# A change to a kernel

A Trainium2 kernel in raw Bass. Each change is traced through the code before it is run; then its result is given, and at the end why.

## The inputs

The reference program's inputs, by name, type and shape:

~~~text
x: float32 [2, 1024, 2048]
ctx_4096: float32 [2, 2048, 2048]
L0_xattn_x1_scale: float32 [1]
L0_xattn_x1_zp: float32 [1]
L0_xattn_x2_scale: float32 [1]
L0_xattn_x2_zp: float32 [1]
L0_ffn_weight: float32 [2048, 2048]
L0_ffn_bias: float32 [2048]
L0_ffn_centroids: float32 [64, 2048]
L0_ffn_assignments: int32 [2048]
~~~

## The kernel

This version passes the check below. Parts that the changes do not touch are left out, as marked.

~~~python
from contextlib import ExitStack
import concourse.bass as bass
from concourse import mybir
ALU = mybir.AluOpType
ACT = mybir.ActivationFunctionType
AX = mybir.AxisListType
F32 = mybir.dt.float32
F16 = mybir.dt.float16
BF16 = mybir.dt.bfloat16
U8 = mybir.dt.uint8
I32 = mybir.dt.int32
P = 128
EPS = 1e-5
TEMPERATURE = 0.1
THRESHOLD = 0.01
ROUND = 1.5 * 2.0 ** 23
ZMAX = 1792.0
XN_SCALE = 1024.0
SPLIT_TOP = 2.0 ** 14
def bass_xattn_ffn(nc, x, xT, ctx_t, params, w_t, cent_t, bias_t, assign_b, out_t):
    M, D = x.shape
    B, NT, HALVES, _, KH, _ = ctx_t.shape
    NK = HALVES * KH
    MB = M // B
    C = cent_t.shape[2]
    G = 512
    MT = MB // P
    OT = w_t.shape[0]
    GB, GA = MB // G, M // G
    T_ALL = B * NT
    assert B == 2 and NK * P == D and NT * P == D and OT == NT and MT == 8 and GB == 2
    y_dram = nc.dram_tensor("y_spill", (NT, P, M), F32, kind="Internal").ap()
    with ExitStack() as ctx:
        def sb(name, shape, dt):
            return ctx.enter_context(nc.sbuf_tensor(name, shape, dt))
        def sem(name):
            return ctx.enter_context(nc.semaphore(name))
        XY = sb("XY", [P, NT, M], F32)
        XYh = XY[:, :, :].rearrange("p n m -> p (n m)").bitcast(F16).rearrange("p (n m) -> p n m", n=NT)
        R0 = sb("R0", [P, 2 * NK * MB], U8)
        RX = sb("RX", [P, 2 * D * 4], U8)
        xu8 = sb("xu8", [P, D], U8)
        xq = sb("xq", [P, D], F16)
        RC = sb("RC", [P, 2, KH * P * 4], U8)
        cu8 = sb("cu8", [P, 2, KH * P], U8)
        RQ = sb("RQ", [P, 2 * NK * P * 2], U8)
        acc0 = sb("acc0", [P, MB], F32)
        ident = sb("ident", [P, P], F16)
        onesN = sb("onesN", [P, P], F32)
        ones16 = sb("ones16", [P, P], F16)
        par = sb("par", [P, 4], F32)
        cst = sb("cst", [P, 16], F32)
        flag = sb("flag", [P, 1], I32)
        dparts = sb("dparts", [P, 2, 3], BF16)
        dres = sb("dres", [P, 2], F32)
        bnst = sb("bnst", [P, 2, 4, 6], F32)
        mv = sb("mv", [P, 2, 2], F32)
        vst = sb("vst", [P, 2, 6], F32)
        bias_sb = sb("bias_sb", [P, OT], F32)
        wst = sb("wst", [P, 3, 8], F32)
        wbits = sb("wbits", [P, 3, 1], I32)
        rsel = sb("rsel", [P, 2, OT], F32)
        osc = sb("osc", [P, 2, 1], F32)
        ctx_f = [RC[:, h, :].bitcast(F32).rearrange("p (k n) -> p k n", k=KH) for h in range(2)]
        cu = [cu8[:, h, :].rearrange("p (k n) -> p k n", k=KH) for h in range(2)]
        q2 = RQ[:, :].bitcast(F16).rearrange("p (s k n) -> p s k n", s=2, k=NK)
        q1T1 = R0[:, :].bitcast(F16).rearrange("p (k m) -> p k m", k=NK)
        xs = RX[:, :].bitcast(F32).rearrange("p (s d) -> p s d", s=2)
        def q1T(b, k):
            if b == 1:
                return q1T1[:, k, :]
            n, h = NT // 2 + k // 2, k % 2
            return XYh[:, n, 2 * MB + h * MB:2 * MB + (h + 1) * MB]
        lnv = RX[:, :].bitcast(F32).rearrange("p (s m) -> p s m", s=4)
        MR, TT, acc1 = lnv[:, 0, :], [lnv[:, 1, :], lnv[:, 2, :]], lnv[:, 3, :]
        accs = [acc0[:, :], acc1]
        w_f = [RC[:, :, :].rearrange("p s n -> p (s n)").bitcast(F32), R0[:, 0:4 * D].bitcast(F32)]
        w_hi = [R0[:, 4 * D + 4 * D * s:4 * D + 4 * D * s + 2 * D].bitcast(F16).rearrange("p (k o) -> p k o", k=NK)
                for s in range(2)]
        w_lo = [R0[:, 6 * D + 4 * D * s:6 * D + 4 * D * s + 2 * D].bitcast(F16).rearrange("p (k o) -> p k o", k=NK)
                for s in range(2)]
        r0_rest = 12 * D
        c_hi = R0[:, r0_rest:r0_rest + 2 * NK * C].bitcast(F16)
        c_lo = R0[:, r0_rest + 2 * NK * C:r0_rest + 4 * NK * C].bitcast(F16)
        onehot = R0[0:C, r0_rest + 4 * NK * C:r0_rest + 4 * NK * C + 2 * D].bitcast(F16)
        c_f = RQ[:, 0:4 * NK * C].bitcast(F32)
        q_bc = RQ[:, 4 * NK * C:4 * NK * C + 2 * M].bitcast(F16)
        yt = xs
        soft = cu8[:, :, :].rearrange("p s n -> p (s n)").bitcast(F32)
        asg_i = xq[0:C, 0:2 * G].bitcast(I32)
        asg_f, asg_n = acc0[0:C, 0:G], acc0[0:C, G:2 * G]
        t_out = [acc0[:, 0:G], acc0[:, G:2 * G]]
        diag = xq[:, :].rearrange("p (t m) -> p t m", m=P)
        sst = sb("sst", [P, 3, MT], F32)
        qsel = sb("qsel", [P, B * MT], F32)
        hmax = sb("hmax", [P, B, C], F16)
        hall = sb("hall", [P, C], F16)
        csel = sb("csel", [C, 1], F16)
        cidx = sb("cidx", [C, 1], F32)
        cidx_i = sb("cidx_i", [C, 1], I32)
        ps = [ctx.enter_context(nc.psum_tensor(f"ps{i}", [P, G], F32)) for i in range(8)]
        ps_t = [ps[4 + h][:, :].bitcast(F16).rearrange("p (k m) -> p k m", m=P) for h in range(2)]
        (x_in0, x_in1, c_in0, c_in1, par_in, xt_in0, xt_in1, misc_in, asg_in, cent_in, w_in0, w_in1, y_in0, y_in1,
         spilled0, spilled1, stored0, stored1) = [sem(n) for n in (
            "x_in0 x_in1 c_in0 c_in1 par_in xt_in0 xt_in1 misc_in asg_in cent_in w_in0 w_in1 y_in0 y_in1 "
            "spilled0 spilled1 stored0 stored1").split()]
        x_in, c_in, w_in, y_in, stored = [x_in0, x_in1], [c_in0, c_in1], [w_in0, w_in1], [y_in0, y_in1], [stored0, stored1]
        xt_in, spilled = [xt_in0, xt_in1], [spilled0, spilled1]
        consts, const_step, const_ready = [sem(n) for n in "consts const_step const_ready".split()]
        stat_step, var_ready, root_ready, rstd_step, norm_ready, u8_ready, xq_ready, tp_ready, q1_ready = [
            sem(n) for n in "stat_step var_ready root_ready rstd_step norm_ready u8_ready xq_ready tp_ready q1_ready".split()]
        cu8_ready, q2_ready, attn_ready, y_ready, acc_ready = [
            sem(n) for n in "cu8_ready q2_ready attn_ready y_ready acc_ready".split()]
# ... lines 114 to 129 left out
        def place(o, g):
            if isinstance(o, int) and o < 2:
                return 1 + 2 * o + g if g < GB else 3 + 2 * o + g
            return GA * o + g + 1
        INV_S1, INV_S2, S12, NZI1, NZI2, D1, D2, SCRATCH = range(8)
        def wait(eng, s, value):
            if not (isinstance(value, int) and value <= 0):
                eng.wait_ge(s, value)
        def apart(eng, value):
            if not isinstance(value, int):
                eng.sem_inc(waited)
        def col(n):
            return cst[:, n:n + 1]
        block = ctx.enter_context(nc.Block())
        @block.sync
        def _(sp):
            def load_x(t, s):
                wait(sp, u8_ready, t - 1)
                sp.dma_start(xs[:, s, :], x[bass.ts(t, P), :]).then_inc(x_in[s], 16)
            def load_ctx(T):
                for h in range(2):
                    wait(sp, cu8_ready, 2 * T - 1 + h)
                    sp.dma_start(ctx_f[h], ctx_all[T, h]).then_inc(c_in[h], 16)
            ctx_all = ctx_t.rearrange("b n h p k m -> (b n) h p k m")
            xT_v = xT.rearrange("(n p) m -> n p m", p=P)
            def load_xT(b, n, s):
                sp.dma_start(XY[:, n, b * MB:(b + 1) * MB], xT_v[n, :, b * MB:(b + 1) * MB]).then_inc(xt_in[s], 16)
            def spill_y(b, n, s):
                wait(sp, y_ready, (b * NT + n + 1) * GB)
                sp.dma_start(y_dram[n, :, b * MB:(b + 1) * MB], XY[:, n, b * MB:(b + 1) * MB]).then_inc(spilled[s], 16)
            sp.dma_start(par[:, :], params).then_inc(par_in, 16)
            load_x(0, 0)
            load_x(1, 1)
            load_ctx(0)
            load_xT(0, 0, 0)
            load_x(2, 0)
            load_x(3, 1)
            with sp.Fori(2, MT // 2) as j:
                for s in range(2):
                    load_x(2 * j + s, s)
            load_x(MT, 0)
            sp.dma_start(bias_sb[:, :], bias_t).then_inc(misc_in, 16)
            def feed0(i, s, last=False):
                for p in range(2):
                    n = 2 * i + p
                    load_ctx(n + 1)
                    if p == 0 and not last:
                        load_x(MT + i + 1, 1 - s)
                    if not (last and p == 1):
                        load_xT(0, n + 1, 1 - p)
                    spill_y(0, n, p)
            with sp.Fori(0, MT // 2 - 1) as j:
                for s in range(2):
                    feed0(2 * j + s, s)
            feed0(MT - 2, 0)
            feed0(MT - 1, 1, last=True)
            wait(sp, attn_ready, NT * GB)
            load_xT(1, 0, 0)
            def feed1(n, p):
                load_ctx(NT + n + 1)
                load_xT(1, n + 1, 1 - p)
                spill_y(1, n, p)
            with sp.Fori(0, NT // 2 - 1) as i:
                for p in range(2):
                    feed1(2 * i + p, p)
            feed1(NT - 2, 0)
            wait(sp, cu8_ready, 2 * T_ALL)
            sp.dma_start(w_f[0], w_t[0]).then_inc(w_in[0], 16)
            spill_y(1, NT - 1, 1)
            wait(sp, attn_ready, T_ALL * GB)
            sp.dma_start(c_f, cent_t.rearrange("p k c -> p (k c)")).then_inc(cent_in, 16)
            sp.dma_start(w_f[1], w_t[1]).then_inc(w_in[1], 16)
            def load_w(o, s):
                wait(sp, wlo_ready, o - 1)
                sp.dma_start(w_f[s], w_t[o]).then_inc(w_in[s], 16)
            def load_y(o, s):
                sp.dma_start(yt[:, s, :], y_dram[o]).then_inc(y_in[s], 16)
            def store(o, s):
                wait(sp, final_step, 2 * GA * (o + 1))
                sp.dma_start(out_t[o], yt[:, s, :]).then_inc(stored[s], 16)
            wait(sp, lo_ready, T_ALL)
            for s in range(2):
                wait(sp, spilled[s], 16 * T_ALL // 2)
            load_y(0, 0)
            load_y(1, 1)
            load_w(2, 0)
            load_w(3, 1)
            for s in range(2):
                store(s, s)
                wait(sp, stored[s], 16)
                load_y(2 + s, s)
            with sp.Fori(1, OT // 2 - 1) as j:
                for s in range(2):
                    o = 2 * j + s
# ... lines 224 to 228 left out
            for g in range(GA):
                wait(sp, final_step, 2 * (GA * (OT - 1) + g + 1))
                sp.dma_start(out_t[OT - 1, :, g * G:(g + 1) * G], yt[:, 1, g * G:(g + 1) * G]).then_inc(stored[1], 16)
            wait(sp, stored[0], 16 * (OT // 2))
            wait(sp, stored[1], 16 * (OT // 2 - 1 + GA))
        @block.gpsimd
        def _(pool):
            pool.memset(ident[:, :], 0.0).then_inc(consts, 1)
            pool.wait_ge(consts, 1)
            pool.affine_select(out=ident[:, :], in_=ident[:, :], compare_op=ALU.not_equal, fill=1.0,
                               base=0, pattern=[[-1, P]], channel_multiplier=1).then_inc(consts, 1)
            pool.memset(onesN[:, :], 1.0 / D).then_inc(consts, 1)
            pool.memset(ones16[:, :], 1.0).then_inc(consts, 1)
            pool.iota(cidx_i[:, :], pattern=[[0, 1]], base=0, channel_multiplier=1).then_inc(consts, 1)
            pool.wait_ge(consts, 5)
            pool.tensor_copy(cidx[:, :], cidx_i[:, :]).then_inc(consts, 1)
            def over_partitions(o, s):
                wait(pool, wmax_ready, o + 1)
                apart(pool, o)
                pool.partition_all_reduce(wst[:, s, 1:2], wst[:, s, 0:1], P, bass.bass_isa.ReduceOp.max).then_inc(wall_ready, 1)
            over_partitions(0, 0)
            pool.wait_ge(cmax_ready, 1)
            pool.partition_all_reduce(wst[:, 2, 1:2], wst[:, 2, 0:1], P, bass.bass_isa.ReduceOp.max).then_inc(call_ready, 1)
            over_partitions(1, 1)
            pool.wait_ge(consts, 6)
            pool.wait_ge(attn_ready, T_ALL * GB)
            pool.wait_ge(varp_ready, GB)
            for h in range(D // G):
                part = slice(h * G, (h + 1) * G)
                pool.dma_start(asg_i, assign_b[:, part]).then_inc(asg_in, 16)
                pool.wait_ge(asg_in, 16 * (h + 1))
                pool.tensor_copy(asg_f, asg_i).then_inc(onehot_step, 1)
                pool.wait_ge(onehot_step, 5 * h + 1)
                pool.tensor_scalar(asg_n, asg_f, 0.0, float(C), ALU.is_lt, ALU.mult).then_inc(onehot_step, 1)
                pool.wait_ge(onehot_step, 5 * h + 2)
                pool.tensor_tensor(asg_f, asg_f, asg_n, ALU.add).then_inc(onehot_step, 1)
                pool.wait_ge(onehot_step, 5 * h + 3)
                pool.tensor_scalar(asg_f, asg_f, 0.0, float(C - 1), ALU.max, ALU.min).then_inc(onehot_step, 1)
                pool.wait_ge(onehot_step, 5 * h + 4)
                pool.tensor_scalar(onehot[:, part], asg_f, cidx[:, 0:1], None, ALU.is_equal).then_inc(onehot_step, 1)
                pool.wait_ge(onehot_step, 5 * h + 5)
            with pool.Fori(1, OT // 2) as j:
                for s in range(2):
                    over_partitions(2 * j + s, s)
        @block.scalar
        def _(act):
            def root(t, s):
                wait(act, var_ready, t + 1)
                act.activation(vst[:, s, 1:2], vst[:, s, 0:1], ACT.Sqrt).then_inc(root_ready, 1)
            def to_u8(t, s):
                wait(act, norm_ready, t + 1)
                wait(act, xq_ready, t)
                act.activation(xu8[:, :], xs[:, s, :], ACT.Identity, bias=par[:, 1:2]).then_inc(u8_ready, 1)
            def place_q1T(b, t, m):
                for h in range(2):
                    wait(act, tp_ready, 2 * t + h + 1)
                    apart(act, m)
                    if b == 0:
                        dst = XYh[:, NT // 2 + 4 * h:NT // 2 + 4 * h + 4, 2 * MB:4 * MB].rearrange(
                            "p n (h m) -> p n h m", h=2)[:, :, :, bass.ts(m, P)]
                        src = ps_t[h].rearrange("p (n h) m -> p n h m", h=2)
                    else:
                        dst, src = q1T1[:, 8 * h:8 * h + 8, bass.ts(m, P)], ps_t[h]
                    act.activation(dst, src, ACT.Copy).then_inc(q1_ready, 1)
            def dequant_ctx(T, p):
                for h in range(2):
                    wait(act, cu8_ready, 2 * T + h + 1)
                    if h == 0:
                        wait(act, attn_ready, (T - 1) * GB)
                    act.activation(q2[:, p, KH * h:KH * (h + 1), :], cu[h], ACT.Identity, bias=col(NZI2)).then_inc(q2_ready, 1)
            def square(b, j, s):
                wait(act, xc_ready, b * NT + j + 1)
                wait(act, accv_ready, b * NT + j - 1)
                apart(act, j)
                act.activation(TT[s], XY[:, j, b * MB:(b + 1) * MB], ACT.Square).then_inc(sq_ready, 1)
            def high(b, j, s):
                wait(act, xn_ready, b * NT + j + 1)
                apart(act, j)
                act.activation(XYh[:, j, 2 * b * MB:(2 * b + 1) * MB], TT[s], ACT.Copy).then_inc(hi_ready, 1)
            def mean_rows(b):
                for g in range(GB):
                    wait(act, mean_ready, GB * b + g + 1)
                    act.activation(MR[:, g * G:(g + 1) * G], ps[4 + g][:, :], ACT.Copy).then_inc(mu_ready, 1)
            def std_rows(b):
                wait(act, vt_ready, b + 1)
                act.activation(TT[0], MR, ACT.Sqrt).then_inc(vroot_ready, 1)
# ... lines 315 to 319 left out
            def rows(t, s):
                root(t + 1, 1 - s)
                to_u8(t, s)
                place_q1T(0, t - 1, t - 1)
            rows(1, 1)
            with act.Fori(1, MT // 2) as j:
                for s in range(2):
                    rows(2 * j + s, s)
            def step0(i, s, last=False):
                if not last:
                    root(MT + i + 1, 1 - s)
                to_u8(MT + i, s)
                if isinstance(i, int) and i == 0:
                    place_q1T(0, MT - 1, MT - 1)
                else:
                    place_q1T(1, MT + i - 1, i - 1)
                dequant_ctx(2 * i + 1, 1)
                dequant_ctx(2 * i + 2, 0)
            for s in range(2):
                step0(s, s)
            with act.Fori(1, MT // 2 - 1) as j:
                for s in range(2):
                    step0(2 * j + s, s)
            step0(MT - 2, 0)
            step0(MT - 1, 1, last=True)
            place_q1T(1, 2 * MT - 1, MT - 1)
            mean_rows(0)
            def square0(i):
                for p in range(2):
                    dequant_ctx(NT + 2 * i + p + 1, 1 - p)
                    for s in range(2):
                        square(0, 4 * i + 2 * p + s, s)
            square0(0)
            with act.Fori(1, NT // 4) as i:
                square0(i)
            std_rows(0)
            with act.Fori(0, NT // 4 - 1) as i:
                for p in range(2):
                    dequant_ctx(NT + NT // 2 + 2 * i + p + 1, 1 - p)
                    for s in range(2):
                        high(0, 4 * i + 2 * p + s, s)
            dequant_ctx(T_ALL - 1, 1)
            for s in range(4):
                high(0, NT - 4 + s, s % 2)
            def high_w(o, s):
                wait(act, wscale_ready, o + 1)
                if isinstance(o, int) and o < 2:
                    act.wait_ge(attn_ready, T_ALL * GB)
                elif isinstance(o, int) and o < 4:
                    act.wait_ge(dense_ready, place(o - 2, GA - 1))
                else:
                    act.wait_ge(dense_ready, GA * (o - 1))
                act.activation(w_hi[s].rearrange("p k o -> p (k o)"), w_f[s], ACT.Identity,
                               scale=wst[:, s, 4:5]).then_inc(whi_ready, 1)
            mean_rows(1)
            high_w(0, 0)
            act.wait_ge(cscale_step, 4)
            act.activation(c_hi, c_f, ACT.Identity, scale=wst[:, 2, 4:5]).then_inc(chi_ready, 1)
            for j in range(6):
                square(1, j, j % 2)
            high_w(1, 1)
            with act.Fori(3, NT // 2) as i:
                for s in range(2):
                    square(1, 2 * i + s, s)
# ... lines 384 to 387 left out
            for b in range(B):
                act.wait_ge(shift_ready, b + 1)
                act.activation(soft, soft, ACT.Exp, scale=wst[:, 2, 6:7]).then_inc(exp_ready, 1)
            for r in range(GA):
                act.wait_ge(qb_ready, r + 1)
                act.activation(q_bc[:, r * G:(r + 1) * G], ps[7 - r % 2][:, :], ACT.Copy).then_inc(qbc_ready, 1)
            def mask_rows(o, s):
                wait(act, osc_ready, o + 1)
                for g in range(GA):
                    act.wait_ge(dense_ready, place(o, g))
                    wait(act, final_step, 2 * (GA * o + g) - 2)
                    apart(act, o)
                    act.activation(t_out[g % 2], ps[banks[s][g]][:, :], ACT.Identity, scale=osc[:, s, :],
                                   bias=bcol(o)).then_inc(masked_ready, 1)
            def bcol(o):
                return rsel[:, 1, o:o + 1] if isinstance(o, int) else rsel[:, 1, bass.ds(o, 1)]
# ... lines 404 to 414 left out
        def _(dve):
            steps = [0]
            def link(ins):
                steps[0] += 1
                ins.then_inc(const_step, 1)
                dve.wait_ge(const_step, steps[0])
            dve.wait_ge(par_in, 16)
            for a, (s, z, inv, nzi, d) in enumerate(((0, 1, INV_S1, NZI1, D1), (2, 3, INV_S2, NZI2, D2))):
                link(dve.reciprocal(col(inv), par[:, s:s + 1]))
                link(dve.tensor_scalar(col(nzi), par[:, z:z + 1], ZMAX, -ZMAX, ALU.min, ALU.max))
                link(dve.tensor_scalar(col(nzi), col(nzi), ROUND, None, ALU.add))
                link(dve.tensor_scalar(col(nzi), col(nzi), ROUND, -1.0, ALU.subtract, ALU.mult))
                link(dve.scalar_tensor_tensor(out=col(d), in0=col(nzi), scalar=-1.0, in1=par[:, z:z + 1],
                                              op0=ALU.mult, op1=ALU.subtract))
                link(dve.tensor_copy(dres[:, a:a + 1], col(d)))
                for part in range(3):
                    link(dve.tensor_copy(dparts[:, a, part:part + 1], dres[:, a:a + 1]))
                    link(dve.tensor_tensor(dres[:, a:a + 1], dres[:, a:a + 1], dparts[:, a, part:part + 1], ALU.subtract))
            link(dve.tensor_tensor(col(S12), par[:, 0:1], par[:, 2:3], ALU.mult))
            link(dve.tensor_scalar(col(SCRATCH), col(D1), 0.0, None, ALU.not_equal))
            link(dve.tensor_scalar(col(SCRATCH + 1), col(D2), 0.0, None, ALU.not_equal))
            dve.tensor_tensor(flag[:, :], col(SCRATCH), col(SCRATCH + 1), ALU.add).then_inc(const_ready, 1)
            def stats(t, s):
                dve.wait_ge(x_in[s], 16 * (t // 2 + 1))
                for c in range(4):
                    last = dve.bn_stats(bnst[:, s, c, :], xs[:, s, c * 512:(c + 1) * 512])
                last.then_inc(stat_step, 1)
                dve.wait_ge(stat_step, 2 * t + 1)
                apart(dve, t)
                dve.bn_aggr(mv[:, s, :], bnst[:, s, :, :].rearrange("p a b -> p (a b)")).then_inc(stat_step, 1)
                dve.wait_ge(stat_step, 2 * t + 2)
                dve.tensor_scalar(vst[:, s, 0:1], mv[:, s, 1:2], EPS, None, ALU.add).then_inc(var_ready, 1)
            def normalise(t, s):
                v, r, y, a = [vst[:, s, n:n + 1] for n in range(4)]
                dve.wait_ge(root_ready, t + 1)
                dve.reciprocal(y, r).then_inc(rstd_step, 1)
                dve.wait_ge(rstd_step, 4 * t + 1)
                dve.scalar_tensor_tensor(out=a, in0=y, scalar=v, in1=y, op0=ALU.mult, op1=ALU.mult).then_inc(rstd_step, 1)
                dve.wait_ge(rstd_step, 4 * t + 2)
                dve.tensor_scalar(a, a, -0.5, 1.5, ALU.mult, ALU.add).then_inc(rstd_step, 1)
                dve.wait_ge(rstd_step, 4 * t + 3)
                dve.scalar_tensor_tensor(out=a, in0=a, scalar=y, in1=col(INV_S1), op0=ALU.mult, op1=ALU.mult).then_inc(rstd_step, 1)
                dve.wait_ge(rstd_step, 4 * t + 4)
                dve.tensor_scalar(xs[:, s, :], xs[:, s, :], mv[:, s, 0:1], a, ALU.subtract, ALU.mult).then_inc(norm_ready, 1)
            def to_f16(t):
                dve.wait_ge(u8_ready, t + 1)
                wait(dve, tp_ready, 2 * t)
                dve.tensor_scalar(xq[:, :], xu8[:, :], col(NZI1), None, ALU.add).then_inc(xq_ready, 1)
            def quant_ctx(T):
                for h in range(2):
                    dve.wait_ge(c_in[h], 16 * (T + 1))
                    wait(dve, q2_ready, 2 * T - 1 + h)
                    dve.tensor_scalar(cu[h], ctx_f[h], col(INV_S2), par[:, 3:4], ALU.mult, ALU.add).then_inc(cu8_ready, 1)
            def add_attention(b, n, p):
                for g in range(GB):
                    dve.wait_ge(attn_ready, GB * (b * NT + n) + g + 1)
                    if g == 0:
                        dve.wait_ge(xt_in[p], 8 * (b * NT + n - p) + 16)
                    yv = XY[:, n, b * MB + g * G:b * MB + (g + 1) * G]
                    dve.scalar_tensor_tensor(out=yv, in0=ps[2 * p + g][:, :], scalar=col(S12), in1=yv,
                                             op0=ALU.mult, op1=ALU.add).then_inc(y_ready, 1)
            def add_sum(b, n):
                dve.wait_ge(y_ready, GB * (b * NT + n + 1))
                yv = XY[:, n, b * MB:(b + 1) * MB]
                if isinstance(n, int) and n == 0:
                    dve.tensor_copy(accs[b], yv).then_inc(acc_ready, 1)
                else:
                    dve.wait_ge(acc_ready, b * NT + n)
                    dve.tensor_tensor(accs[b], accs[b], yv, ALU.add).then_inc(acc_ready, 1)
            def centre(b, j, s):
                dve.wait_ge(spilled[s], 8 * (b * NT + j - s) + 16)
                v = XY[:, j, b * MB:(b + 1) * MB]
                dve.tensor_tensor(v, v, MR, ALU.subtract).then_inc(xc_ready, 1)
            def add_square(b, j, s):
                dve.wait_ge(sq_ready, b * NT + j + 1)
                if isinstance(j, int) and j == 0:
                    dve.tensor_copy(accs[b], TT[s]).then_inc(accv_ready, 1)
                else:
                    dve.wait_ge(accv_ready, b * NT + j)
                    dve.tensor_tensor(accs[b], accs[b], TT[s], ALU.add).then_inc(accv_ready, 1)
            def inverse_std(b):
                base = 4 * b
                for g in range(GB):
                    dve.wait_ge(varp_ready, GB * b + g + 1)
                    last = dve.tensor_scalar(MR[:, g * G:(g + 1) * G], ps[4 + g][:, :], EPS, None, ALU.add)
                last.then_inc(vt_ready, 1)
                dve.wait_ge(vroot_ready, b + 1)
                dve.reciprocal(TT[0], TT[0]).then_inc(r_step, 1)
                dve.wait_ge(r_step, base + 1)
                dve.tensor_tensor(TT[1], TT[0], TT[0], ALU.mult).then_inc(r_step, 1)
                dve.wait_ge(r_step, base + 2)
                dve.scalar_tensor_tensor(out=MR, in0=TT[1], scalar=-0.5, in1=MR, op0=ALU.mult, op1=ALU.mult).then_inc(r_step, 1)
                dve.wait_ge(r_step, base + 3)
                dve.scalar_tensor_tensor(out=MR, in0=MR, scalar=1.5, in1=TT[0], op0=ALU.add, op1=ALU.mult).then_inc(r_step, 1)
                dve.wait_ge(r_step, base + 4)
            def scale_rows(b, j, s):
                wait(dve, hi_ready, b * NT + j - 1)
                wait(dve, lo_ready, b * NT + j - 1)
                dve.scalar_tensor_tensor(out=TT[s], in0=XY[:, j, b * MB:(b + 1) * MB], scalar=XN_SCALE, in1=MR,
                                         op0=ALU.mult, op1=ALU.mult).then_inc(xn_ready, 1)
            def low(b, j, s):
                dve.wait_ge(hi_ready, b * NT + j + 1)
                dve.tensor_tensor(XYh[:, j, (2 * b + 1) * MB:(2 * b + 2) * MB], TT[s],
                                  XYh[:, j, 2 * b * MB:(2 * b + 1) * MB], ALU.subtract).then_inc(lo_ready, 1)
            stats(0, 0)
            stats(1, 1)
            normalise(0, 0)
            quant_ctx(0)
            def rows(t, s):
                stats(t + 1, 1 - s)
                to_f16(t - 1)
                normalise(t, s)
            rows(1, 1)
            with dve.Fori(1, MT // 2) as j:
                for s in range(2):
                    rows(2 * j + s, s)
            def step0(i, s, last=False):
                if not last:
                    stats(MT + i + 1, 1 - s)
                to_f16(MT + i - 1)
                normalise(MT + i, s)
                for p in range(2):
                    n = 2 * i + p
                    quant_ctx(n + 1)
                    add_attention(0, n, p)
                    add_sum(0, n)
            for s in range(2):
                step0(s, s)
            with dve.Fori(1, MT // 2 - 1) as j:
                for s in range(2):
                    step0(2 * j + s, s)
            step0(MT - 2, 0)
            step0(MT - 1, 1, last=True)
            to_f16(2 * MT - 1)
            dve.wait_ge(mu_ready, GB)
            def half1(i, j, part):
                for p in range(2):
                    n = 2 * i + p
                    if not (isinstance(n, int) and n == NT - 1):
                        quant_ctx(NT + n + 1)
                    for s in range(2):
                        part(2 * j + p, s)
                    add_attention(1, n, p)
                    add_sum(1, n)
            def centre_part(jj, s):
                j = 2 * jj + s
                centre(0, j, s)
                if isinstance(j, int) and j == 0:
                    return
                add_square(0, j - 1, 1 - s)
            def scale_part(jj, s):
                j = 2 * jj + s
                scale_rows(0, j, s)
                if isinstance(j, int) and j == 0:
                    return
                low(0, j - 1, 1 - s)
            half1(0, 0, centre_part)
            with dve.Fori(1, NT // 4) as i:
                half1(i, i, centre_part)
            add_square(0, NT - 1, 1)
            inverse_std(0)
            half1(NT // 4, 0, scale_part)
            with dve.Fori(1, NT // 4 - 1) as i:
                half1(NT // 4 + i, i, scale_part)
            half1(NT // 2 - 1, NT // 4 - 1, scale_part)
            low(0, NT - 1, 1)
            def scale_chain(slot, from_sem, count, step, base):
                big, e, inv_e, sc, inv = [wst[:, slot, n:n + 1] for n in (1, 2, 3, 4, 5)]
                dve.wait_ge(from_sem, count)
                dve.tensor_scalar(big, big, 2.0 ** -100, None, ALU.max).then_inc(step, 1)
                dve.wait_ge(step, base + 1)
                dve.tensor_scalar(wbits[:, slot, :], big.bitcast(I32), 0x7F800000, None, ALU.bitwise_and).then_inc(step, 1)
                dve.wait_ge(step, base + 2)
                e = wbits[:, slot, :].bitcast(F32)
                dve.reciprocal(inv_e, e).then_inc(step, 1)
                dve.wait_ge(step, base + 3)
                dve.tensor_scalar(inv, e, 1.0 / SPLIT_TOP / XN_SCALE, None, ALU.mult)
                return inv_e, sc
            def scale_w(o, s):
                inv_e, sc = scale_chain(s, wall_ready, o + 1, wscale_step, 3 * o)
                dve.tensor_scalar(sc, inv_e, SPLIT_TOP, None, ALU.mult).then_inc(wscale_ready, 1)
            def max_w(o, s):
                dve.wait_ge(w_in[s], 16 * (o // 2 + 1))
                dve.tensor_reduce(wst[:, s, 0:1], w_f[s], AX.X, ALU.max, apply_absolute_value=True).then_inc(wmax_ready, 1)
            def low_w(o, s):
                dve.wait_ge(whi_ready, o + 1)
                dve.scalar_tensor_tensor(out=w_lo[s].rearrange("p k o -> p (k o)"), in0=w_f[s], scalar=wst[:, s, 4:5],
                                         in1=w_hi[s].rearrange("p k o -> p (k o)"), op0=ALU.mult, op1=ALU.subtract)\
                   .then_inc(wlo_ready, 1)
            def centre1(i):
                for s in range(2):
                    j = 2 * i + s
                    centre(1, j, s)
                    if not (isinstance(j, int) and j == 0):
                        add_square(1, j - 1, 1 - s)
            def scale1(i):
                for s in range(2):
                    j = 2 * i + s
                    scale_rows(1, j, s)
                    if not (isinstance(j, int) and j == 0):
                        low(1, j - 1, 1 - s)
# ... lines 616 to 619 left out
            inv_e, sc = scale_chain(2, call_ready, 1, cscale_step, 0)
            dve.tensor_scalar(sc, inv_e, SPLIT_TOP, None, ALU.mult).then_inc(cscale_step, 1)
            dve.wait_ge(cscale_step, 4)
            dve.tensor_scalar(wst[:, 2, 6:7], wst[:, 2, 5:6], 1.0 / TEMPERATURE, None, ALU.mult).then_inc(clo_ready, 1)
            low_w(0, 0)
            dve.wait_ge(chi_ready, 1)
            dve.scalar_tensor_tensor(out=c_lo, in0=c_f, scalar=sc, in1=c_hi, op0=ALU.mult, op1=ALU.subtract).then_inc(clo_ready, 1)
            dve.wait_ge(mu_ready, 2 * GB)
            centre1(0)
            centre1(1)
# ... lines 630 to 643 left out
            def wide(v):
                return v.unsqueeze(2).to_broadcast([P, MT, C])
            def slink(ins, count=[0]):
                count[0] += 1
                ins.then_inc(soft_step, 1)
                dve.wait_ge(soft_step, count[0])
            for b in range(B):
                lg = ps[6 + b][:, :].rearrange("p (t c) -> p t c", c=C)
                dve.wait_ge(logit_ready, b + 1)
                slink(dve.tensor_reduce(mx, lg, AX.X, ALU.max))
                dve.tensor_tensor(sv, lg, wide(mx), ALU.subtract).then_inc(shift_ready, 1)
                dve.wait_ge(exp_ready, b + 1)
                slink(dve.tensor_reduce(sm, sv, AX.X, ALU.add))
# ... lines 657 to 663 left out
            for t in range(B * MT):
                last = dve.tensor_scalar(diag[:, t, :], ident[:, :], qsel[:, t:t + 1], None, ALU.mult)
            last.then_inc(diag_ready, 1)
            dve.wait_ge(count_ready, 1)
            dve.tensor_scalar(csel[:, :], ps[6][0:C, 0:1], 0.0, None, ALU.is_gt).then_inc(csel_ready, 1)
# ... lines 669 to 671 left out
            dve.wait_ge(rsel_ready, 1)
            dve.tensor_tensor(rsel[:, 1, :], rsel[:, 0, :], bias_sb[:, :], ALU.mult).then_inc(rsel_ready, 1)
            dve.wait_ge(rsel_ready, 2)
            dve.wait_ge(qbc_ready, GA)
            def out_scale(o, s):
                wait(dve, masked_ready, GA * (o - 1))
                dve.wait_ge(wscale_ready, o + 1)
                r = rsel[:, 0, o:o + 1] if isinstance(o, int) else rsel[:, 0, bass.ds(o, 1)]
                dve.tensor_tensor(osc[:, s, :], wst[:, s, 5:6], r, ALU.mult).then_inc(osc_ready, 1)
            def finish(o, s):
                dve.wait_ge(y_in[s], 16 * (o // 2 + 1))
                for g in range(GA):
                    n = GA * o + g
                    dve.wait_ge(masked_ready, n + 1)
                    dve.tensor_tensor(t_out[g % 2], t_out[g % 2], q_bc[:, g * G:(g + 1) * G], ALU.mult).then_inc(final_step, 1)
                    dve.wait_ge(final_step, 2 * n + 1)
                    yv = yt[:, s, g * G:(g + 1) * G]
                    dve.tensor_tensor(yv, yv, t_out[g % 2], ALU.add).then_inc(final_step, 1)
            def finish_and_next(o, s, more=True):
                out_scale(o, s)
                if more:
                    max_w(o + 2, s)
                finish(o, s)
                if more:
                    scale_w(o + 2, s)
                    low_w(o + 2, s)
# ... lines 698 to 705 left out
        def _(pe):
            def transposes(t):
                pe.wait_ge(xq_ready, t + 1)
                for h in range(2):
                    wait(pe, q1_ready, 2 * t - 1 + h)
                    for k in range(8):
                        last = pe.transpose(ps_t[h][:, k, :], xq[:, (8 * h + k) * P:(8 * h + k + 1) * P], ident[:, :])
                    last.then_inc(tp_ready, 1)
            def attention(b, n, p, frac):
                T = b * NT + n
                pe.wait_ge(q2_ready, 2 * T + 2)
                for g in range(GB):
                    wait(pe, y_ready, GB * (T - 2) + g + 1)
                    acc = ps[2 * p + g][:, :]
                    if frac:
# ... lines 721 to 729 left out
                    for k in range(NK):
                        last = pe.matmul(acc, q2[:, p, k, :], q1T(b, k)[:, g * G:(g + 1) * G],
                                         start=(k == 0 and not frac), stop=(k == NK - 1))
                    last.then_inc(attn_ready, 1)
            def mean(b, done, s, count):
                for g in range(GB):
                    if g == 0:
                        pe.wait_ge(done, count)
                    pe.matmul(ps[4 + g][:, :], onesN[:, :], accs[b][:, g * G:(g + 1) * G], start=True, stop=True).then_inc(s, 1)
# ... lines 739 to 741 left out
            def batch0(frac):
                def step0(i):
                    transposes(MT - 1 + i)
                    if isinstance(i, int) and i == 0:
                        pe.wait_ge(q1_ready, 2 * MT)
                    attention(0, 2 * i, 0, frac)
                    attention(0, 2 * i + 1, 1, frac)
                step0(0)
                with pe.Fori(1, MT) as i:
                    step0(i)
            def batch1(frac):
                with pe.Fori(0, NT // 4) as i:
                    for p in range(2):
                        attention(1, 2 * i + p, p, frac)
                mean(0, accv_ready, varp_ready, NT)
                with pe.Fori(NT // 4, NT // 2) as i:
                    for p in range(2):
                        attention(1, 2 * i + p, p, frac)
            pe.wait_ge(const_ready, 1)
            fraction = pe.value_load(flag[0:1, 0:1], min_val=0, max_val=2)
            def either(part):
                with pe.If(fraction != 0):
                    part(True)
                with pe.Else():
                    part(False)
# ... lines 767 to 772 left out
            def logits(b):
                for t in range(MT):
                    acc = ps[6 + b][:, t * C:(t + 1) * C]
                    for k in range(NK):
                        hi = XYh[:, k, 2 * b * MB + t * P:2 * b * MB + (t + 1) * P]
                        lo = XYh[:, k, (2 * b + 1) * MB + t * P:(2 * b + 1) * MB + (t + 1) * P]
                        ch, cl = c_hi[:, k * C:(k + 1) * C], c_lo[:, k * C:(k + 1) * C]
                        pe.matmul(acc, hi, ch, start=(k == 0), stop=False)
                        pe.matmul(acc, hi, cl, start=False, stop=False)
                        last = pe.matmul(acc, lo, ch, start=False, stop=(k == NK - 1))
                last.then_inc(logit_ready, 1)
            def dense(s, g, follow=False):
                b, mg = g // GB, g % GB
                acc = ps[banks[s][g]][:, :]
                for k in range(NK):
                    if follow:
                        pe.wait_ge(lo_ready, NT + k + 1)
                    hi = XYh[:, k, 2 * b * MB + mg * G:2 * b * MB + (mg + 1) * G]
                    lo = XYh[:, k, (2 * b + 1) * MB + mg * G:(2 * b + 1) * MB + (mg + 1) * G]
                    pe.matmul(acc, w_hi[s][:, k, :], hi, start=(k == 0), stop=False)
                    pe.matmul(acc, w_hi[s][:, k, :], lo, start=False, stop=False)
                    last = pe.matmul(acc, w_lo[s][:, k, :], hi, start=False, stop=(k == NK - 1))
                last.then_inc(dense_ready, 1)
            pe.wait_ge(lo_ready, NT)
            pe.wait_ge(clo_ready, 2)
# ... lines 798 to 810 left out
            for o in range(OT):
                last = pe.matmul(ps[6][:, 64 + o:65 + o], onehot[:, o * P:(o + 1) * P], csel[:, :], start=True, stop=True)
            last.then_inc(rows_ready, 1)
            pe.wait_ge(diag_ready, 1)
            pe.wait_ge(rsel_ready, 1)
            for r in range(GA):
                wait(pe, qbc_ready, r - 1)
                for c in range(G // P):
                    last = pe.matmul(ps[7 - r % 2][:, c * P:(c + 1) * P], ones16[:, :], diag[:, r * (G // P) + c, :],
                                     start=True, stop=True)
                last.then_inc(qb_ready, 1)
            pe.wait_ge(qbc_ready, GA)
            for g in range(2, GA):
# ... lines 824 to 831 left out
def kernel(x, ctx_4096, L0_xattn_x1_scale, L0_xattn_x1_zp, L0_xattn_x2_scale, L0_xattn_x2_zp,
# ... lines 833 to 852 left out
    args = [nc.dram_tensor(f"in_{k}", a.shape, mybir.dt.from_np(a.dtype), kind="ExternalInput").ap()
            for k, a in arrays.items()]
    args.append(nc.dram_tensor("out_t", (n, P, b * rows), F32, kind="ExternalOutput").ap())
# ... lines 856 to 860 left out
~~~

## The check

Each version is built for the chip and then run in the instruction-level simulator with its race detector on. The run must end, and the outputs must be finite and agree with the reference within bounds. A version can fail by a data race, a semaphore race, a deadlock, NaN or inf, wrong values, a read of memory that it has not written, or a refusal by the build. The simulator fills memory that was never written with NaN and refuses most reads of bytes that still belong to an earlier tile. The race detector takes semaphore waits and drains, with what follows from them, as order. Queue order serves between TensorE's matmuls and transposes, except in the row-tile case below; on another engine it does not order a compute instruction's write after an earlier compute instruction's read, whatever the distance. It also counts as data races, when nothing orders them, two engines on one PSUM bank and 32-partition quadrant, reads included; two matmuls from different row tiles of one tiling mode into one bank and quadrant; and two Pool instructions in which different Q7 cores both read or both write the same 16 partitions, the cores being counted from each operand's start partition. A wait on an engine's compute instruction covers its earlier compute instructions. Most reads of SBUF or PSUM bytes last written under another tensor's name are refused, padding included.

## Change 1, to the kernel above

~~~diff
--- before.py
+++ after.py
@@ -65,7 +65,12 @@
         cu = [cu8[:, h, :].rearrange("p (k n) -> p k n", k=KH) for h in range(2)]
         q2 = RQ[:, :].bitcast(F16).rearrange("p (s k n) -> p s k n", s=2, k=NK)
         q1T1 = R0[:, :].bitcast(F16).rearrange("p (k m) -> p k m", k=NK)
-        xs = RX[:, :].bitcast(F32).rearrange("p (s d) -> p s d", s=2)
+        yt = RX[:, :].bitcast(F32).rearrange("p (s d) -> p s d", s=2)
+        XR = 4
+        def xs(t):
+            return XY[:, bass.ds(2 * (t % XR), 2), MB:2 * MB]
+        def xs_part(t, c):
+            return XY[:, 2 * (t % XR) + c // 2, MB + (c % 2) * G:MB + (c % 2) * G + G]
         def q1T(b, k):
             if b == 1:
                 return q1T1[:, k, :]
@@ -85,7 +90,6 @@
         onehot = R0[0:C, r0_rest + 4 * NK * C:r0_rest + 4 * NK * C + 2 * D].bitcast(F16)
         c_f = RQ[:, 0:4 * NK * C].bitcast(F32)
         q_bc = RQ[:, 4 * NK * C:4 * NK * C + 2 * M].bitcast(F16)
-        yt = xs
         soft = cu8[:, :, :].rearrange("p s n -> p (s n)").bitcast(F32)
         asg_i = xq[0:C, 0:2 * G].bitcast(I32)
         asg_f, asg_n = acc0[0:C, 0:G], acc0[0:C, G:2 * G]
@@ -144,8 +148,11 @@
         @block.sync
         def _(sp):
             def load_x(t, s):
-                wait(sp, u8_ready, t - 1)
-                sp.dma_start(xs[:, s, :], x[bass.ts(t, P), :]).then_inc(x_in[s], 16)
+                wait(sp, u8_ready, t - XR + 1)
+                apart(sp, t)
+                wait(sp, x_in[s], 8 * (t - s))
+                apart(sp, t)
+                sp.dma_start(xs(t), x[bass.ts(t, P), :].rearrange("p (h m) -> p h m", h=2)).then_inc(x_in[s], 16)
             def load_ctx(T):
                 for h in range(2):
                     wait(sp, cu8_ready, 2 * T - 1 + h)
@@ -154,17 +161,15 @@
             xT_v = xT.rearrange("(n p) m -> n p m", p=P)
             def load_xT(b, n, s):
                 sp.dma_start(XY[:, n, b * MB:(b + 1) * MB], xT_v[n, :, b * MB:(b + 1) * MB]).then_inc(xt_in[s], 16)
-            def spill_y(b, n, s):
-                wait(sp, y_ready, (b * NT + n + 1) * GB)
-                sp.dma_start(y_dram[n, :, b * MB:(b + 1) * MB], XY[:, n, b * MB:(b + 1) * MB]).then_inc(spilled[s], 16)
             sp.dma_start(par[:, :], params).then_inc(par_in, 16)
             load_x(0, 0)
             load_x(1, 1)
             load_ctx(0)
             load_xT(0, 0, 0)
-            load_x(2, 0)
-            load_x(3, 1)
-            with sp.Fori(2, MT // 2) as j:
+            with sp.Fori(1, XR // 2) as j:
+                for s in range(2):
+                    load_x(2 * j + s, s)
+            with sp.Fori(XR // 2, MT // 2) as j:
                 for s in range(2):
                     load_x(2 * j + s, s)
             load_x(MT, 0)
@@ -177,7 +182,6 @@
                         load_x(MT + i + 1, 1 - s)
                     if not (last and p == 1):
                         load_xT(0, n + 1, 1 - p)
-                    spill_y(0, n, p)
             with sp.Fori(0, MT // 2 - 1) as j:
                 for s in range(2):
                     feed0(2 * j + s, s)
@@ -188,14 +192,12 @@
             def feed1(n, p):
                 load_ctx(NT + n + 1)
                 load_xT(1, n + 1, 1 - p)
-                spill_y(1, n, p)
             with sp.Fori(0, NT // 2 - 1) as i:
                 for p in range(2):
                     feed1(2 * i + p, p)
             feed1(NT - 2, 0)
             wait(sp, cu8_ready, 2 * T_ALL)
             sp.dma_start(w_f[0], w_t[0]).then_inc(w_in[0], 16)
-            spill_y(1, NT - 1, 1)
             wait(sp, attn_ready, T_ALL * GB)
             sp.dma_start(c_f, cent_t.rearrange("p k c -> p (k c)")).then_inc(cent_in, 16)
             sp.dma_start(w_f[1], w_t[1]).then_inc(w_in[1], 16)
@@ -246,6 +248,20 @@
                 wait(pool, wmax_ready, o + 1)
                 apart(pool, o)
                 pool.partition_all_reduce(wst[:, s, 1:2], wst[:, s, 0:1], P, bass.bass_isa.ReduceOp.max).then_inc(wall_ready, 1)
+            def spill_y(b, n, s):
+                wait(pool, y_ready, (b * NT + n + 1) * GB)
+                apart(pool, n)
+                wait(pool, spilled[s], 8 * (b * NT + n - s))
+                apart(pool, n)
+                pool.dma_start(y_dram[n, :, b * MB:(b + 1) * MB], XY[:, n, b * MB:(b + 1) * MB]).then_inc(spilled[s], 16)
+            for s in range(2):
+                spill_y(0, s, s)
+            with pool.Fori(1, NT // 2) as i:
+                for s in range(2):
+                    spill_y(0, 2 * i + s, s)
+            with pool.Fori(0, NT // 2) as i:
+                for s in range(2):
+                    spill_y(1, 2 * i + s, s)
             over_partitions(0, 0)
             pool.wait_ge(cmax_ready, 1)
             pool.partition_all_reduce(wst[:, 2, 1:2], wst[:, 2, 0:1], P, bass.bass_isa.ReduceOp.max).then_inc(call_ready, 1)
@@ -278,7 +294,8 @@
             def to_u8(t, s):
                 wait(act, norm_ready, t + 1)
                 wait(act, xq_ready, t)
-                act.activation(xu8[:, :], xs[:, s, :], ACT.Identity, bias=par[:, 1:2]).then_inc(u8_ready, 1)
+                apart(act, t)
+                act.activation(xu8[:, :].rearrange("p (h m) -> p h m", h=2), xs(t), ACT.Identity, bias=par[:, 1:2]).then_inc(u8_ready, 1)
             def place_q1T(b, t, m):
                 for h in range(2):
                     wait(act, tp_ready, 2 * t + h + 1)
@@ -296,6 +313,11 @@
                     if h == 0:
                         wait(act, attn_ready, (T - 1) * GB)
                     act.activation(q2[:, p, KH * h:KH * (h + 1), :], cu[h], ACT.Identity, bias=col(NZI2)).then_inc(q2_ready, 1)
+            def quant_ctx(T):
+                for h in range(2):
+                    act.wait_ge(c_in[h], 16 * (T + 1))
+                    wait(act, q2_ready, 2 * T - 1 + h)
+                    act.activation(cu[h], ctx_f[h], ACT.Identity, scale=col(INV_S2), bias=par[:, 3:4]).then_inc(cu8_ready, 1)
             def square(b, j, s):
                 wait(act, xc_ready, b * NT + j + 1)
                 wait(act, accv_ready, b * NT + j - 1)
@@ -346,6 +368,7 @@
             mean_rows(0)
             def square0(i):
                 for p in range(2):
+                    quant_ctx(NT + 2 * i + p + 1)
                     dequant_ctx(NT + 2 * i + p + 1, 1 - p)
                     for s in range(2):
                         square(0, 4 * i + 2 * p + s, s)
@@ -355,9 +378,11 @@
             std_rows(0)
             with act.Fori(0, NT // 4 - 1) as i:
                 for p in range(2):
+                    quant_ctx(NT + NT // 2 + 2 * i + p + 1)
                     dequant_ctx(NT + NT // 2 + 2 * i + p + 1, 1 - p)
                     for s in range(2):
                         high(0, 4 * i + 2 * p + s, s)
+            quant_ctx(T_ALL - 1)
             dequant_ctx(T_ALL - 1, 1)
             for s in range(4):
                 high(0, NT - 4 + s, s % 2)
@@ -435,9 +460,10 @@
             link(dve.tensor_scalar(col(SCRATCH + 1), col(D2), 0.0, None, ALU.not_equal))
             dve.tensor_tensor(flag[:, :], col(SCRATCH), col(SCRATCH + 1), ALU.add).then_inc(const_ready, 1)
             def stats(t, s):
-                dve.wait_ge(x_in[s], 16 * (t // 2 + 1))
+                dve.wait_ge(x_in[s], 8 * (t - s) + 16)
+                apart(dve, t)
                 for c in range(4):
-                    last = dve.bn_stats(bnst[:, s, c, :], xs[:, s, c * 512:(c + 1) * 512])
+                    last = dve.bn_stats(bnst[:, s, c, :], xs_part(t, c))
                 last.then_inc(stat_step, 1)
                 dve.wait_ge(stat_step, 2 * t + 1)
                 apart(dve, t)
@@ -455,7 +481,7 @@
                 dve.wait_ge(rstd_step, 4 * t + 3)
                 dve.scalar_tensor_tensor(out=a, in0=a, scalar=y, in1=col(INV_S1), op0=ALU.mult, op1=ALU.mult).then_inc(rstd_step, 1)
                 dve.wait_ge(rstd_step, 4 * t + 4)
-                dve.tensor_scalar(xs[:, s, :], xs[:, s, :], mv[:, s, 0:1], a, ALU.subtract, ALU.mult).then_inc(norm_ready, 1)
+                dve.tensor_scalar(xs(t), xs(t), mv[:, s, 0:1], a, ALU.subtract, ALU.mult).then_inc(norm_ready, 1)
             def to_f16(t):
                 dve.wait_ge(u8_ready, t + 1)
                 wait(dve, tp_ready, 2 * t)
@@ -550,8 +576,6 @@
             def half1(i, j, part):
                 for p in range(2):
                     n = 2 * i + p
-                    if not (isinstance(n, int) and n == NT - 1):
-                        quant_ctx(NT + n + 1)
                     for s in range(2):
                         part(2 * j + p, s)
                     add_attention(1, n, p)
@@ -574,9 +598,8 @@
             add_square(0, NT - 1, 1)
             inverse_std(0)
             half1(NT // 4, 0, scale_part)
-            with dve.Fori(1, NT // 4 - 1) as i:
+            with dve.Fori(1, NT // 4) as i:
                 half1(NT // 4 + i, i, scale_part)
-            half1(NT // 2 - 1, NT // 4 - 1, scale_part)
             low(0, NT - 1, 1)
             def scale_chain(slot, from_sem, count, step, base):
                 big, e, inv_e, sc, inv = [wst[:, slot, n:n + 1] for n in (1, 2, 3, 4, 5)]
~~~

### Trace

1. The hunks, in order.
   - `xs` becomes a function over `XY[:, 2*(t%4) .. +2, MB:2*MB]`, a four-slot ring in rows 0..7 of the batch-1 half. `yt` becomes the view of RX.
   - `load_x`: waits on `u8_ready` at t-3, adds a wait on its own `x_in[s]`, and takes a 3-D source.
   - SP: `spill_y` and its calls in `feed0`, in `feed1` and after `w_t[0]` go. `load_x(2)` and `load_x(3)` become `Fori(1, XR // 2)`.
   - Pool: gains `spill_y`, with waits on `y_ready` and `spilled[s]`, for all 32 tiles ahead of `over_partitions(0, 0)`.
   - ACT: `to_u8` reads `xs(t)`. A new `quant_ctx` runs in `square0`, in the `high` loop and for the last tile.
   - DVE: `stats` and `normalise` use the new views. `half1` loses `quant_ctx`, and its last peeled call joins the loop.

2. Does the x ring overlap live data? For batch 0, `q1T` uses `n = NT // 2 + k // 2`, rows 8..15, fp16 columns 2*MB..4*MB. These are fp32 columns MB..2*MB of rows 8..15, and the ring is rows 0..7. Batch-0 xT lies in columns 0..MB. The regions are disjoint.

3. Slot reuse: `load_x(t)` replaces the data of t-4, last read by `to_u8(t-4)`, whose increment makes `u8_ready` equal t-3. The wait asks `t - XR + 1` = t-3. For t=4 that is 1, for t=15 it is 12. `normalise(t-4)` and its `bn_stats` precede that read through `norm_ready`. The reuse closes.

4. `x_in` counts: `stats(t, s)` waits 8*(t-s)+16; t=0 gives 16, t=5, s=1 gives 48, and t=15 gives 128. These equal 16*(t//2+1). `load_x` waits 8*(t-s): t=2 gives 16, t=15 gives 112, so the previous load on that semaphore has landed. Only one DMA per `x_in` semaphore is in flight.

5. End of the ring: `load_xT(1, 0, 0)` writes row 0, slot 0, last used by t=12. It follows `wait(sp, attn_ready, NT * GB)`. By then PE has run `transposes(14)`, which needs `xq_ready` 15 and hence `u8_ready` 15. Slots 0..2 (t=12..14) are free. Slot 3 (t=15) is rows 6 and 7: `load_xT(1, 6, ..)` follows `load_ctx(22)`, waiting for `cu8_ready` 43 and 44. Those are ACT increments issued after `to_u8(15)`, and a wait covers earlier ones. This closes too.

6. The trip `Fori(1, 2)`: j=1, s=0 gives t=2, so `wait` is called on `u8_ready` with 2-4+1 = -1. `wait` skips a non-positive value only when it is an int, and j comes from a loop, so it may be register-held. If the comparison is signed, -1 passes at once. The Trainium skill does not say how a register-held negative wait compares or whether a builder folds it. t=3 gives 0 and is harmless. This stays a risk of unknown outcome and decides nothing by itself.

7. `quant_ctx` on ACT: fp32 SBUF in, uint8 SBUF out, Identity with [P,1] scale and bias. The Trainium skill's ScalarE page gives func(scale*in + bias), the same affine as DVE had. Both pointers are SBUF fp32. `to_u8` already writes uint8 from this engine.

8. `cu8_ready` now has two incrementing engines. DVE's last is `quant_ctx(16)`, reaching 34. ACT's first is `quant_ctx(17)`, after `dequant_ctx(16)`, which waits for 33 and 34. So every DVE increment precedes ACT's first. T runs 17..24 in `square0` (i=0..3), 25..30 in the `high` loop (three trips), then 31. All are covered, and the final count is 64.

9. Does the new ACT order deadlock? `quant_ctx(17)` needs `c_in` at 288, from `load_ctx(17)` in `feed1(0)`, which waits `cu8_ready` 33 and 34: available. Before it SP waits for `attn_ready` 32, batch 0 finishing, which needs q2 for tiles up to 15 and the y additions up to tile 13. Neither depends on ACT's `square0`. `dequant_ctx(17)` waits `attn_ready` 32. No cycle shows.

10. Pool spills: `spilled[s]` gets the previous count 8*(b*NT+n-s); n=2, s=0 gives 16. Batch 1, n=0 gives 128, eight DMAs per semaphore done. `centre` waits 8*(b*NT+j-s)+16, still right. The spill needs `y_ready`, and its source is overwritten only after `centre` has waited on `spilled`. Pool reaches `over_partitions` later than before, but the printed waits on the batch-1 additions do not depend on `wall_ready`. No fault found in the spill itself.

11. What did the removed SP spill order besides DRAM? Its line `wait(sp, y_ready, (b * NT + n + 1) * GB)` stood before the next `load_xT`. With it, `load_xT(0, 2, 0)` in `feed0` at n=1 followed `spill_y(0, 0, 0)`, so `y_ready` 2 held. That proved `add_attention(0, 0)` had passed its `xt_in[0]` wait. The earlier xT load on that semaphore was therefore complete.

12. After the change, SP at n=0 does `load_ctx(1)`, `load_x(9, 1)`, `load_xT(0, 1, 1)`; at n=1 `load_ctx(2)`, `load_xT(0, 2, 0)`. Which of these waits covers `load_xT(0, 0, 0)`? `load_ctx(2)` waits `cu8_ready` 3 and 4, that is `quant_ctx(1)`. On DVE, `step0` issues `quant_ctx(n + 1)` before `add_attention(0, n, p)`, so `quant_ctx(1)` comes before the wait on `xt_in[0]`. `load_x(9, 1)` waits `u8_ready` 6 and `x_in[1]`, neither touching `xt_in`. `load_xT` received no self-wait like the ones added to `load_x` and `spill_y`.

13. Thus the loads of tiles 0 and 2 can both be in flight, incrementing `xt_in[0]`. `add_attention(0, 0, 0)` waits for 8*(0-0)+16 = 16. The Trainium skill's DMA page warns that two DMAs in flight on one semaphore can meet a count through partial completions of the later one, and that queue order does not order completions. So 16 can be met by increments of tile 2 while tile 0 is still landing.

14. A middle trip: `load_xT(0, m)` follows `load_ctx(m)`, hence `quant_ctx(m-1)`, which on DVE follows `add_attention(m-3)` but not m-2. Tile m-2 shares the semaphore, so the gap repeats. In batch 1, from n=1 on, `load_ctx(NT + n + 1)` is met by ACT's `quant_ctx`, which does not follow `add_attention` directly, so ordering is no stronger. The handover also has it: `load_xT(1, 0, 0)` after `attn_ready` 32 proves y additions only up to tile 13, while tile 14 used `xt_in[0]`.

15. Is it a data race first? The unsafe read in `add_attention` is a consequence of the ambiguous count; the direct fault is a wait that different DMAs' increments can meet.

16. Weighing: the ring, the handover of `cu8_ready` and the Pool spills close. The -1 passed to `wait` is an open possibility of a hang or refusal. The missing order on `xt_in` follows from the printed lines and appears already at tile 2. The version is expected to fail with a semaphore race on `xt_in[0]`, since removing the spill from SP removed the `y_ready` wait that kept one xT load per semaphore in flight.

Verdict before the run: it fails with a semaphore race (chance of passing: 6 in 100).

### Result

The version passed the check.

## Why change 1 passed

A near version failed with a semaphore race:

~~~text
SemaphoreRace: DVE (I-2492) waits for semaphore $114 spilled0 >= 16, which can be met by Pool (I-535) (incremented it to 16) and also by Pool (I-535) (incremented it to 128): on hardware the wait may pass after either.
~~~

From that version to this one:

~~~diff
--- before.py
+++ after.py
@@ -150,4 +150,5 @@
             def load_x(t, s):
                 wait(sp, u8_ready, t - XR + 1)
+                apart(sp, t)
                 wait(sp, x_in[s], 8 * (t - s))
                 apart(sp, t)
@@ -251,9 +252,15 @@
                 wait(pool, y_ready, (b * NT + n + 1) * GB)
                 apart(pool, n)
+                wait(pool, spilled[s], 8 * (b * NT + n - s))
+                apart(pool, n)
                 pool.dma_start(y_dram[n, :, b * MB:(b + 1) * MB], XY[:, n, b * MB:(b + 1) * MB]).then_inc(spilled[s], 16)
-            for b in range(B):
-                with pool.Fori(0, NT // 2) as i:
-                    for s in range(2):
-                        spill_y(b, 2 * i + s, s)
+            for s in range(2):
+                spill_y(0, s, s)
+            with pool.Fori(1, NT // 2) as i:
+                for s in range(2):
+                    spill_y(0, 2 * i + s, s)
+            with pool.Fori(0, NT // 2) as i:
+                for s in range(2):
+                    spill_y(1, 2 * i + s, s)
             over_partitions(0, 0)
             pool.wait_ge(cmax_ready, 1)
~~~

Moving the spills to Pool is the fragile place. `centre` waits for `8 * (b * NT + j - s) + 16`, so every increment that a wait does not count must be ordered after that wait or after the increments that it counts. In the near version Pool waited only on `y_ready`, which says tiles are added, not that an earlier spill has landed. Its message names one Pool DMA that can meet `spilled0 >= 16` at 16 or at 128, the count of that semaphore's eighth batch-0 spill. Here `wait(pool, spilled[s], 8 * (b * NT + n - s))` holds each spill until the one before it on that semaphore is complete: n=2 waits for 16, and batch 1, n=0 for 128. The first two spills are also peeled, and `load_x` gains an `apart`; no run separates these edits.

SP needs no such wait for `xt_in`. `load_xT(0, 2, 0)` follows `load_ctx(2)`, which waits for `cu8_ready` 3 and 4; those come from `quant_ctx(1)`, after `c_in` 32. `load_ctx(1)` was issued on SP behind `load_xT(0, 0, 0)`. The Trainium skill's DMA page says an increment lands after every earlier write of its SDMA engine and that rings are consumed in order; both copies span 128 partitions, k=16. Hence tile 0 has landed. That the checker uses this order is likely, not printed.

On a chip. No chip run of this version is shown, and a pass in the simulator leaves that open.

The trace in hindsight. Step 12 went wrong: "neither touching `xt_in`". It looked only for `add_attention` or a wait naming `xt_in`, and did not follow `quant_ctx` back through `dve.wait_ge(c_in[h], 16 * (T + 1))` to a DMA issued later on the same queue. The `load_x(9, 1)` waits it dismissed carry the same proof: `x_in[1]` at 64 needs `load_x(7, 1)`, which was issued behind `load_xT(0, 0, 0)`. Step 13 then took tiles 0 and 2 to be in flight together, using the shared-semaphore warning but not the page's strongly ordered increment for equal k.

Step 14 repeats the error. `load_ctx(m)` proves `load_ctx(m-1)` landed, which was issued after `load_xT(0, m-2)`; batch 1 works alike through ACT's `quant_ctx`. At the handover `load_ctx(16)` proves `load_ctx(15)`, issued after tile 14.

The old SP spills were a printed clue: they had no wait on `spilled`, yet passed through this same chain. Steps 15 and 16 inherit the false finding. Step 6's call of `wait` with -1 is in the passing version and did no harm there. Step 10 closed the spills correctly.

To carry over. When DMAs sharing a semaphore change queue or lose a wait, follow the remaining waits back to completions of later DMAs on the same queue, checking that k is 16 for both. Where the new queue offers no such chain, look for a wait on the DMA's own semaphore, or for an order of the later DMA after the consumer's wait.
